# A change to a kernel

A Trainium2 kernel in raw Bass. Each change is traced through the code before it is run; then its result is given, and at the end why.

## The inputs

The reference program's inputs, by name, type and shape:

~~~text
x: float32 [1, 2048, 256]
ctx_768: float32 [1, 1601, 192]
mask_BxS2_bf1: bool [1, 1601]
L0_xattn_g_norm: float32 [256]
L0_xattn_null_kv: float32 [2, 64]
L0_xattn_Wq: float32 [256, 1024]
L0_xattn_Wkv: float32 [192, 2048]
L0_xattn_Wout: float32 [1024, 256]
L0_xattn_g_out: float32 [256]
L0_ffn_k0: bool [512, 1024]
L0_ffn_k1: bool [1024, 1024]
L0_ffn_k2: bool [1024, 256]
L0_ffn_s0: float32 []
L0_ffn_s1: float32 []
L0_ffn_s2: float32 []
~~~

## The kernel

This version passes the check below. Parts that the changes do not touch are left out, as marked.

~~~python
from contextlib import ExitStack
import concourse.bass as bass
from concourse import mybir
F32 = mybir.dt.float32
F32R = mybir.dt.float32r
U8 = mybir.dt.uint8
ALU = mybir.AluOpType
ACT = mybir.ActivationFunctionType
AX = mybir.AxisListType
P = 128
SEQ, DIM = 2048, 256
CTX, CDIM = 1601, 192
HEADS, HD = 16, 64
INNER = HEADS * HD
PAIRS = HEADS // 2
QT = SEQ // P
QB, QW = 4, 512
DC = DIM // P
KEYS = CTX + 1
KT = (KEYS + P - 1) // P
KPAD = KT * P
NULL_TILE, NULL_ROW = CTX // P, CTX % P
CAUG = CDIM + 2
C1 = CAUG - P
KCH = KPAD // 4
MXW = 402
MXH = 2 * MXW
FF = 1024
FK = FF // P
EPS = 1e-5
SCALE = float(HD) ** -0.5
MASKED = -30000.0
STEPS = QB * KT
RING = 4
CREDIT = 4
assert STEPS % RING == 0 and 4 * MXW >= KEYS and 4 * MXW <= KPAD and KPAD % 4 == 0
L_STEPS = {qb: KT * (qb + 1) + 2 for qb in range(QB - 1)}
# ... lines 38 to 52 left out
        steps = [s for s in range(SA_FIRST, SA_LAST + 1) if s not in busy]
# ... lines 54 to 71 left out
    def queries(c):
        return [("XT", 2 * c), next(values), ("XT", 2 * c + 1), next(values), ("Q", c), next(values)]
# ... lines 74 to 97 left out
CT_N = (KT + 1) // 2
XT_N = QT // 2
V_FIRST = 7
SA_FIRST, SA_LAST = 10, 47
C_STEP = 30
PLAN_FIRST, FIRST_N = plan_side(True, False)
PLAN, SIDE_N = plan_side(False, False)
PLAN_LAST, LAST_N = plan_side(False, True)
C_JOBS = [n for jobs in PLAN_LAST.values() for n, job in jobs if job[0] == "C"]
HEAD, HEAD_N = plan_head()
BEFORE_1 = HEAD_N + FIRST_N
TOTAL_N = BEFORE_1 + (PAIRS - 2) * SIDE_N + LAST_N
assert SIDE_N % 2 == 0 and TOTAL_N % 2 == 0
def gpsimd_sums(g, s, last):
    if g == 0:
        return True
    return s % 3 == 0 if last else SA_FIRST <= s <= SA_LAST + 2 and s % 2 == 0
def plan_chain():
    roots, steps = [], []
    for k in range(8):
        if k < 4:
            roots.append(("A", k))
            steps.append(("A1", k))
        if 1 <= k < 5:
            roots.append(("B", k - 1))
            steps += [("B1", k - 1), ("B2", k - 1), ("B3", k - 1), ("B4", k - 1)]
        if 2 <= k < 6:
            steps.append(("C1", k - 2))
    return {r: n for n, r in enumerate(roots)}, {s: n + 1 for n, s in enumerate(steps)}
SQ, ORDER = plan_chain()
CHAIN_N = len(ORDER)
def hi_rows(g):
    return slice(HD * g, HD * g + HD)
def lo_rows(g):
    return slice(HD * (1 - g), HD * (1 - g) + HD)
def shift_row(g):
    return HD * (1 - g)
def consumed(s):
    return (KT - 1) * (s // KT) + max(s % KT, 1)
def xattn_ffn_kernel(nc, x, ctx_in, mask, g_norm, null_kv, wq, wkv, wout, g_out, k0, k1, k2, s0, s1, s2, out):
    v_dram = nc.dram_tensor("v_scratch", [PAIRS, P, KT, P], F32, kind="Internal").ap()
    o_dram = nc.dram_tensor("o_scratch", [PAIRS, P, SEQ], F32, kind="Internal").ap()
    with ExitStack() as es:
        def psum(name, shape):
            return es.enter_context(nc.psum_tensor(name, shape, F32))
        def sem(name):
            return es.enter_context(nc.semaphore(name))
        start = (nc.sbuf_base + 63) // 64 * 64
        at = {"": start}
        def sb(name, shape, dt=F32, region=""):
            size = 1
            for n in shape[1:]:
                size *= n
            size = (size * (1 if dt == U8 else 4) + 63) // 64 * 64
            t = nc.alloc_sbuf_tensor_at(name, shape, dt, offset=at[region])
            at[region] += size
            return t
        ident = sb("ident", [P, P])
        ones = sb("ones", [P, HD])
        epscol = sb("epscol", [P, 1])
        minus_half = sb("minus_half", [P, 4])
# ... lines 159 to 170 left out
        def operands(u):
            for g in range(2):
                qdup[u].append(sb(f"qdup{u}{g}", [P, SEQ], F32R))
                qrest[u].append(sb(f"qrest{u}{g}", [P, SEQ], F32R))
                khl[u].append(sb(f"khl{u}{g}", [P, KPAD], F32R))
                krest[u].append(sb(f"krest{u}{g}", [P, KPAD], F32R))
# ... lines 177 to 210 left out
        k1raw = sb("k1raw", [P, FK, FF], U8, region="tail0")
        k2raw = sb("k2raw", [P, FK, DIM], U8, region="tail0")
        otb = sb("otb", [P, PAIRS, QW], region="tail0")
        xres = sb("xres", [P, QT, DIM], region="tail0")
# ... lines 215 to 220 left out
        ysb = [sb(f"ysb{r}", [P, DIM], region="tail1") for r in range(2)]
        w1 = sb("w1", [P, FK, FF], F32R, region="tail1")
        yhi = sb("yhi", [P, DC, QW], F32R, region="tail1")
        ylo = sb("ylo", [P, DC, QW], F32R, region="tail1")
        h0hi = sb("h0hi", [P, FK, QW], F32R, region="tail1")
        h0lo = sb("h0lo", [P, FK, QW], F32R, region="tail1")
        h1hi = sb("h1hi", [P, FK, QW], F32R, region="tail1")
        h1lo = sb("h1lo", [P, FK, QW], F32R, region="tail1")
        hf = [sb(f"hf{r}", [P, QW], region="tail1") for r in range(2)]
        fT = [sb(f"fT{m}", [P, QW], region="tail1") for m in range(DC)]
        attn = [sb(f"attn{r}", [P, DIM], region="small") for r in range(2)]
        obuf = [sb(f"obuf{r}", [P, DIM], region="tail1") for r in range(2)]
        cst = [sb(f"cst{r}", [P, 2, 6], region="small") for r in range(2)]
        cmv = [sb(f"cmv{r}", [P, 2, 2], region="small") for r in range(2)]
        csd = [sb(f"csd{r}", [P, 2], region="small") for r in range(2)]
        crs = [sb(f"crs{r}", [P, 2], region="small") for r in range(2)]
        y0 = sb("y0", [P, 4, DIM], region="vp0")
        y0st = sb("y0st", [P, 4, 6], region="vp0")
        y0mv = [sb(f"y0mv{r}", [P, 4, 2], region="vp0") for r in range(2)]
        y0var = [sb(f"y0var{r}", [P, 4], region="vp0") for r in range(2)]
        y0rs = [sb(f"y0rs{r}", [P, 4], region="vp0") for r in range(2)]
# ... lines 242 to 247 left out
        ps_t = ps_o
        ps_f = [ps_side[0][:, 0, :], ps_side[0][:, 1, :], ps_side[1][:, 1, :]]
# ... lines 250 to 273 left out
        pv_done = sem("pv_done")
# ... lines 275 to 278 left out
        o_stored = [sem(f"o_stored{r}") for r in range(2)]
        ld_tail, ld_raw, ot_loaded = sem("ld_tail"), sem("ld_raw"), sem("ot_loaded")
        s2_made, w_small_made, w1_made = sem("s2_made"), sem("w_small_made"), sem("w1_made")
        y0_stats, y0_var, y0_root = sem("y0_stats"), sem("y0_var"), sem("y0_root")
        y0_step, y0_made, half_made = sem("y0_step"), sem("y0_made"), sem("half_made")
        c_made, c_free = sem("c_made"), sem("c_free")
        t_made, t_free = sem("t_made"), sem("t_free")
        f_made, f_free = sem("f_made"), sem("f_free")
        h_made, h_free = sem("h_made"), sem("h_free")
        split_step = sem("split_step")
        cv_made, csd_made = sem("cv_made"), sem("csd_made")
        cstep = sem("cstep")
        stood = sem("stood")
        y_made, yhi_made, y_split = sem("y_made"), sem("yhi_made"), sem("y_split")
        fT_made = sem("fT_made")
        res_made = sem("res_made")
        out_stored = [sem(f"out_stored{r}") for r in range(2)]
        block = es.enter_context(nc.Block())
        def slot_of(j, pair):
            if pair is None:
                return j % 2, j // 2
            if isinstance(pair[0], int) and pair[0] == 0:
                j += HEAD_N
                return j % 2, j // 2
            j += BEFORE_1
            return j % 2, j // 2 + (pair[0] - 1) * (SIDE_N // 2)
        FIRST_PAIR, LAST_PAIR = (0, 0, 0), (PAIRS - 1, (PAIRS - 1) // 2, (PAIRS - 1) % 2)
        def after(pair):
            if pair is None:
                return FIRST_PAIR
            n, half, u = pair
            return n + 1, half + u, 1 - u
        def pair_loop(eng, body):
            body(FIRST_PAIR, PLAN_FIRST, True, False)
            with eng.Fori(0, PAIRS // 2 - 1) as it:
                body((2 * it + 1, it, 1), PLAN, False, False)
                body((2 * it + 2, it + 1, 0), PLAN, False, False)
            body(LAST_PAIR, PLAN_LAST, False, True)
        def turns_before(b):
            return 0 if isinstance(b, int) and b == 0 else 8 * b - 4
        def add_tile(eng, n, s, g):
            qb, kt = s // KT, s % KT
            a = acc[g][qb % 2][:, :]
            eng.wait_ge(p_made[g], 1 + STEPS * n + s + 1)
            eng.wait_ge(sum_done[g], CREDIT + (KT - 1) * (QB * n + qb) + kt - 1)
            so_far = prob[g][(s - 1) % RING][:, :] if kt == 1 else a
            eng.tensor_tensor(a, so_far, prob[g][s % RING][:, :], ALU.add).then_inc(sum_done[g], 1)
        def load_pair_weights(eng, n, u):
            c = n * P
            eng.dma_start(wqp[u][:, :, :], wq[:, bass.ds(c, P)].rearrange("(c p) n -> p c n", p=P)).then_inc(w_loaded[u], 16)
            eng.dma_start(wkp0[u][:, :], wkv[0:P, bass.ds(c, P)]).then_inc(w_loaded[u], 16)
            eng.dma_start(wkp1[u][0:CDIM - P, :], wkv[P:CDIM, bass.ds(c, P)]).then_inc(w_loaded[u], 16)
        @block.sync
        def _(sp):
# ... lines 333 to 353 left out
            def store_v(kt):
                sp.wait_ge(vh_free, 2 * (kt + 1))
                sp.dma_start(v_dram[:, :, kt, :].rearrange("r p d -> p r d"),
                             vsb[kt % 2][:, :].rearrange("p (r d) -> p r d", d=P)).then_inc(v_stored[kt % 2], 16)
            def copy_k(n, u):
                sp.wait_ge(k_hi, 8 * n + 8)
                for g in range(2):
                    sp.dma_start(krest[u][g][hi_rows(g), :].bitcast(F32), khl[u][g][hi_rows(g), :].bitcast(F32)).then_inc(k_copied, 16)
            def copy_q(n, u, cols, chunks, copied):
                sp.wait_ge(q_hi, 8 * n + 2 * chunks)
                for g in range(2):
                    sp.dma_start(qdup[u][g][lo_rows(g), cols].bitcast(F32), qdup[u][g][hi_rows(g), cols].bitcast(F32)).then_inc(copied, 16)
            def set_shift(n, u, g):
                sp.wait_ge(row_made[g], n + 1)
                r = shift_row(g)
                sp.dma_start(qrest[u][g][r:r + 1, :].bitcast(F32),
                             rowbuf[g][:, :].bitcast(F32)).then_inc(shift_set, 16)
            for _, job in HEAD:
# ... lines 372 to 384 left out
                elif job[0] == "MX":
                    set_shift(0, 0, 1)
            def load_ot(b):
                sp.dma_start(otb[:, :, :], o_dram[:, :, bass.ds(b * QW, QW)].rearrange("k p q -> p k q")).then_inc(ot_loaded, 16)
            def body(pair, plan, first, last):
                n, half, u = pair
                nn, nhalf, nu = after(pair)
                def store_o(n, qb):
                    sp.wait_ge(norm_done, 2 + 4 * n + qb + 1)
                    sp.dma_start(o_dram[n, :, qb * QW:(qb + 1) * QW], onorm[qb % 2][:, :]).then_inc(o_stored[qb % 2], 16)
                if not last:
                    if not first:
# ... lines 397 to 399 left out
                    if not first:
                        store_o(n - 1, QB - 1)
                        sp.wait_ge(pv_done, CREDIT + STEPS * n)
                    sp.dma_start(vp[nu][:, :, :], v_dram[nn]).then_inc(v_loaded, 16)
                    copy_q(nn, nu, slice(0, SEQ), 4, q_copied)
                else:
                    store_o(n - 1, QB - 1)
                    sp.wait_ge(pv_done, CREDIT + STEPS * n)
                    sp.dma_start(k0raw[:, :, :], k0.rearrange("(c p) n -> p c n", p=P)).then_inc(ld_raw, 16)
                    sp.dma_start(k2raw[:, :, :], k2.rearrange("(c p) n -> p c n", p=P)).then_inc(ld_raw, 16)
                    sp.dma_start(k1raw[:, :, :], k1.rearrange("(c p) n -> p c n", p=P)).then_inc(ld_raw, 16)
                    sp.dma_start(wo_sb[:, :, :], wout.rearrange("(c p) n -> p c n", p=P)).then_inc(ld_tail, 16)
                    sp.dma_start(xres[:, :, :], x[0].rearrange("(t p) d -> p t d", p=P)).then_inc(ld_tail, 16)
                    sp.dma_start(gout[:, :], g_out.unsqueeze(0).broadcast_to([P, DIM])).then_inc(ld_tail, 16)
                store_o(n, 0)
                if not last:
# ... lines 416 to 418 left out
                else:
                    sp.wait_ge(o_stored[0], 16 * 2 * PAIRS)
                    load_ot(0)
                store_o(n, 1)
                store_o(n, 2)
                if not last:
                    set_shift(nn, nu, 1)
                else:
                    store_o(n, 3)
            pair_loop(sp, body)
            def store_out(b):
                for t in range(4):
                    sp.wait_ge(res_made, 4 * b + t + 1)
                    sp.dma_start(out[0, bass.ds(b * QW + t * P, P), :], obuf[t % 2][:, :]).then_inc(out_stored[t % 2], 16)
            sp.wait_ge(o_stored[1], 16 * 2 * PAIRS)
            sp.wait_ge(y0_var, 2)
            load_ot(1)
            for r in range(2):
                sp.wait_ge(o_stored[r], 16 * (1 + 2 * PAIRS))
            with sp.Fori(0, QB - 2) as b:
                sp.wait_ge(c_made, 4 * b + 4)
                load_ot(b + 2)
                store_out(b)
            store_out(QB - 2)
            store_out(QB - 1)
            for r in range(2):
                sp.wait_ge(out_stored[r], 16 * (1 + 2 * QB))
        @block.gpsimd
        def _(gp):
            gp.memset(ctxA[:, NULL_TILE, :], 0.0).then_inc(clear_ctx, 1)
            gp.memset(mask8[:, :], 0).then_inc(clear_ctx, 1)
            gp.memset(ident[:, :], 0.0).then_inc(ident_made, 1)
            gp.wait_ge(ident_made, 1)
# ... lines 452 to 456 left out
            gp.wait_ge(clear_ctx, 2)
            gp.memset(wv1[CDIM - P:C1, :], 0.0).then_inc(init, 1)
            for u in range(2):
                gp.memset(wkp1[u][CDIM - P:C1, :], 0.0).then_inc(init, 1)
            gp.wait_ge(init, 4)
            gp.memset(epscol[:, :], EPS)
            gp.memset(minus_half[:, :], -0.5).then_inc(half_made, 1)
            gp.memset(eps2col[:, :], EPS * EPS).then_inc(init, 1)
            gp.memset(ctxA[:, 0:NULL_TILE, CDIM + 1:CAUG], 0.0).then_inc(null_set, 1)
# ... lines 466 to 469 left out
            def clear_operands(u):
                gp.wait_ge(init, 5 + 6 * u)
                gp.wait_ge(null_set, 2)
                for g in range(2):
                    gp.wait_ge(init, 5 + 6 * u + 2 * g)
                    gp.memset(qrest[u][g][lo_rows(g), :].bitcast(F32), 0.0).then_inc(init, 1)
                    gp.memset(krest[u][g][lo_rows(g), :].bitcast(F32), 0.0).then_inc(init, 1)
                gp.wait_ge(init, 9 + 6 * u)
                for g in range(2):
                    gp.wait_ge(init, 9 + 6 * u + g)
                    r = shift_row(g)
                    gp.memset(krest[u][g][r:r + 1, :].bitcast(F32), 1.0).then_inc(init, 1)
# ... lines 482 to 489 left out
            def body(pair, plan, first, last):
                n, half, u = pair
                def normalise(n, qb):
                    gp.wait_ge(rec_made, 4 * n + qb + 1)
                    gp.wait_ge(o_copied, 2 + 4 * n + qb + 1)
                    gp.wait_ge(o_stored[qb % 2], 16 * (1 + 2 * n + qb // 2))
                    gp.tensor_tensor(onorm[qb % 2][:, :], oraw[qb % 2][:, :], rec[qb % 2][:, :],
                                     ALU.mult).then_inc(norm_done, 1)
                for s in range(STEPS):
                    for g in range(2):
# ... lines 500 to 506 left out
                    if last and s in (C_STEP + 4, C_STEP + 8):
                        r = (s - C_STEP - 4) // 4
                        gp.wait_ge(half_made, 1)
                        gp.wait_ge(y0_var, 2 + r)
                        gp.tensor_scalar(y0var[r][:, :], y0mv[r][:, :, 1], EPS, None, ALU.add).then_inc(y0_root, 1)
                        gp.wait_ge(y0_root, 2 * r + 1)
                        gp.tensor_tensor(y0rs[r][:, :], y0var[r][:, :], minus_half[:, :], ALU.pow).then_inc(y0_root, 1)
                if last:
                    normalise(n, QB - 1)
            gp.sem_inc(norm_done, 2)
            gp.sem_inc(o_stored[0], 16)
            gp.sem_inc(o_stored[1], 16)
            gp.sem_inc(sum_done[0], CREDIT)
            pair_loop(gp, body)
            gp.wait_ge(ld_raw, 48)
            gp.wait_ge(pv_done, CREDIT + STEPS * PAIRS)
            for k in range(FK):
                gp.tensor_scalar(w1[:, k, :], k1raw[:, k, :], 2.0, -1.0, ALU.mult, ALU.add).then_inc(w1_made, 1)
        @block.scalar
        def _(act):
            act.sem_inc(o_copied, 2)
            act.sem_inc(p_made[0], 1)
            act.sem_inc(p_made[1], 1)
            act.sem_inc(f_free, 3)
            def wait_side(j, pair):
                slot, before = slot_of(j, pair)
                act.wait_ge(side_made[slot], before + 1)
                return slot
            def side(j, job, pair):
                nxt, _, nu = after(pair)
                if job[0] == "K":
                    if job[1] == 0 and pair is not None:
                        for r in range(2):
                            act.wait_ge(v_stored[r], 16 * ((KT + 1 - r) // 2))
                        act.wait_ge(keybias_made, 2)
                    slot = wait_side(j, pair)
                    cols = slice(job[1] * KCH, (job[1] + 1) * KCH)
                    for g in range(2):
                        act.activation(khl[nu][g][hi_rows(g), cols], ps_side[slot][hi_rows(g), 0, 0:KCH],
                                       ACT.Copy).then_inc(k_hi, 1)
                elif job[0] == "Q":
                    slot = wait_side(j, pair)
                    cols = slice(job[1] * QW, (job[1] + 1) * QW)
                    for g in range(2):
                        act.activation(qdup[nu][g][hi_rows(g), cols], ps_side[slot][hi_rows(g), 0, :],
                                       ACT.Copy).then_inc(q_hi, 1)
                elif job[0] == "MX":
                    slot = wait_side(j, pair)
                    g = job[1]
                    act.wait_ge(shift_set, 32 * nxt)
                    act.activation(rowbuf[g][:, :], ps_side[slot][0:QT, 0, 0:P], ACT.Copy,
                                   scale=-1.0).then_inc(row_made[g], 1)
                    act.wait_ge(row_made[g], nxt + 1)
                    act.sem_inc(side_free[slot], 1)
            def evac_v(h):
                kt, half = h // 2, h % 2
                act.wait_ge(vh_made, h + 1)
                if half == 0 and kt >= 2:
                    act.wait_ge(v_stored[kt % 2], 16 * (kt // 2))
                act.activation(vsb[kt % 2][:, half * 512:(half + 1) * 512], ps_o[h % 2][:, :],
                               ACT.Copy).then_inc(vh_free, 1)
            roots = iter(range(4))
            def root():
                c = next(roots)
                act.wait_ge(ln_var, c + 1)
                act.activation(sd[:, 4 * c:4 * c + 4], mv[:, 4 * c:4 * c + 4, 1], ACT.Sqrt, scale=1.0 + EPS,
                               bias=eps2col[:, :]).then_inc(ln_sd, 1)
            act.wait_ge(init, 5)
            for n, job in HEAD:
                if job[0] == "CT":
# ... lines 577 to 580 left out
                    act.activation(cT0[:, cols], ps_s[i % 2][:, 0:tiles * P], ACT.Copy)
                    act.activation(cT1[:, cols], ps_s[i % 2][0:C1, 2 * P:(2 + tiles) * P], ACT.Copy).then_inc(tr_free, 1)
                    if i >= CT_N - 2:
                        root()
# ... lines 585 to 601 left out
            def body(pair, plan, first, last):
                n, half, u = pair
                def copy_o(n, qb):
                    act.wait_ge(pv_done, CREDIT + STEPS * n + KT * (qb + 1))
                    act.wait_ge(norm_done, 4 * n + qb + 1)
                    act.activation(oraw[qb % 2][:, :], ps_o[qb % 2][:, :], ACT.Copy).then_inc(o_copied, 1)
                for s in range(STEPS):
                    kt = s % KT
                    freed = consumed(s - RING) + CREDIT if s >= RING else consumed(STEPS + s - RING) + CREDIT - (KT - 1) * QB
                    for g in range(2):
                        act.wait_ge(s_made[g], STEPS * n + s + 1)
                        act.wait_ge(pv_done, STEPS * n + s + 1)
                        act.wait_ge(sum_done[g], (KT - 1) * QB * n + freed)
                        act.activation(prob[g][s % RING][:, :], ps_s[g][:, :], ACT.Exp,
                                       bias=keybias[:, kt:kt + 1], scale=SCALE).then_inc(p_made[g], 1)
                    for j, job in plan[s]:
                        side(j, job, pair)
                    if kt == 0 and s:
                        copy_o(n, s // KT - 1)
                    if s == 0 and not first:
                        copy_o(n - 1, QB - 1)
                if last:
                    copy_o(n, QB - 1)
            act.wait_ge(keybias_made, 2)
            pair_loop(act, body)
            def sqrt(i, r, n):
                act.wait_ge(cv_made, n + 1)
                act.activation(csd[i % 2][:, r:r + 1], cmv[i % 2][:, r, 1:2], ACT.Sqrt, bias=epscol[:, :]).then_inc(csd_made, 1)
            def round_y(b, t):
                act.wait_ge(t_made, turns_before(b) + t + 1)
                act.activation(yhi[:, :, t * P:(t + 1) * P], ps_t[t % 2][:, 0:DIM].rearrange("p (c q) -> p c q", c=DC),
                               ACT.Copy).then_inc(yhi_made, 1)
            def chain(b, k):
                if k < 4:
                    sqrt(k, 0, 8 * (b - 1) + SQ[("A", k)])
                if 1 <= k < 5:
                    sqrt(k - 1, 1, 8 * (b - 1) + SQ[("B", k - 1)])
                if 4 <= k < 8:
                    round_y(b, k - 4)
            for t in range(4):
                round_y(0, t)
            def relu(b, j, scale):
                act.wait_ge(f_made, 18 * b + j + 1)
                act.wait_ge(h_free, 16 * b + j + 1)
                act.activation(hf[j % 2][:, :], ps_f[j % 3], ACT.Relu, scale=scale).then_inc(h_made, 1)
                act.wait_ge(h_made, 16 * b + j + 1)
                act.sem_inc(f_free, 1)
            def tail(b, with_next):
                for m in range(8):
                    relu(b, m, scol[:, 0:1])
                for m in range(8):
                    if with_next:
                        chain(b + 1, m)
                    relu(b, 8 + m, scol[:, 1:2])
                for m in range(DC):
                    j = 16 + m
                    act.wait_ge(f_made, 18 * b + j + 1)
                    act.activation(fT[m][:, :], ps_f[j % 3], ACT.Copy, scale=s2x8[:, :]).then_inc(fT_made, 1)
                    act.wait_ge(fT_made, DC * b + m + 1)
                    act.sem_inc(f_free, 1)
# ... lines 662 to 667 left out
        def _(dve):
# ... lines 669 to 679 left out
            dve.wait_ge(null_set, 2)
            dve.tensor_scalar(ctxA[:, :, CDIM], m13[:, :], -1.0, 1.0, ALU.mult, ALU.add).then_inc(flag_made, 1)
            dve.tensor_tensor(keybias[:, :], m13[:, :], ctxA[:, :, CDIM + 1], ALU.add).then_inc(keybias_made, 1)
            dve.wait_ge(keybias_made, 1)
            dve.tensor_scalar(keybias[:, :], keybias[:, :], -1.0, -MASKED, ALU.add, ALU.mult).then_inc(keybias_made, 1)
            dve.wait_ge(gT_made, 1)
            dve.tensor_copy(gcol[:, :], ps_o[1][:, 0:DC]).then_inc(gcol_made, 1)
# ... lines 687 to 691 left out
            def statistics(c):
                dve.wait_ge(ld_x[c], 16)
                for t in range(4 * c, 4 * c + 4):
                    dve.bn_stats(st[:, t, :], xs[:, t, :]).then_inc(ln_stats, 1)
                dve.wait_ge(ln_stats, 4 * (c + 1))
                for t in range(4 * c, 4 * c + 4):
                    got = dve.bn_aggr(mv[:, t, :], st[:, t, :])
                got.then_inc(ln_var, 1)
            def normalise(c):
                dve.wait_ge(ln_sd, c + 1)
                dve.reciprocal(rs[:, 4 * c:4 * c + 4], sd[:, 4 * c:4 * c + 4]).then_inc(ln_rs, 1)
                dve.wait_ge(ln_rs, c + 1)
                dve.wait_ge(ln_var, c + 1)
                for t in range(4 * c, 4 * c + 4):
                    dve.tensor_scalar(xs[:, t, :], xs[:, t, :], mv[:, t, 0:1], rs[:, t:t + 1],
                                      ALU.subtract, ALU.mult).then_inc(ln_out, 1)
            def side(j, job, pair):
                nxt, _, nu = after(pair)
                slot, before = slot_of(j, pair)
                if job[0] in "KQ":
                    c = job[1]
                    if job[0] == "K":
                        w, hi, whole, rest, lo_done = KCH, khl, k_hi, khl, k_lo
                    else:
                        w, hi, whole, rest, lo_done = QW, qdup, q_hi, qrest, q_lo
                    cols = slice(c * w, (c + 1) * w)
                    for g in range(2):
                        dve.wait_ge(whole, 8 * nxt + 2 * c + g + 1)
                        rows = lo_rows(g) if job[0] == "K" else hi_rows(g)
                        last = dve.tensor_tensor(rest[nu][g][rows, cols], ps_side[slot][hi_rows(g), 0, 0:w],
                                                 hi[nu][g][hi_rows(g), cols].bitcast(F32), ALU.subtract)
                        last.then_inc(lo_done, 1)
                    dve.wait_ge(lo_done, 8 * nxt + 2 * c + 2)
                    dve.sem_inc(side_free[slot], 1)
                elif job[0] == "SA":
                    _, g, qt, half = job
                    dve.wait_ge(side_made[slot], before + 1)
                    dve.reduce_max(mxh[:, g, qt, half:half + 1], ps_side[slot][:, :, 0:MXW], AX.XY).then_inc(side_free[slot], 1)
                    if (qt, half) == (QT - 1, 1):
                        dve.wait_ge(side_free[slot], before + 1)
                        dve.reduce_max(mx[:, g, :], mxh[:, g, :, :], AX.X).then_inc(mx_made, 1)
                elif job[0] == "C":
                    dve.wait_ge(side_made[slot], before + 1)
                    dve.wait_ge(pv_done, CREDIT + STEPS * (PAIRS - 1))
                    for t in range(2 * job[1], 2 * job[1] + 2):
                        dve.bn_stats(y0st[:, t, :], ps_side[slot][:, t % 2, 0:DIM]).then_inc(y0_stats, 1)
                    dve.wait_ge(y0_stats, 2 * job[1] + 2)
                    for t in range(2 * job[1], 2 * job[1] + 2):
                        got = dve.bn_aggr(y0mv[0][:, t, :], y0st[:, t, :])
                    got.then_inc(y0_var, 1)
                elif job[0] in ("L", "LP"):
                    qb = job[1]
                    block = 4 * (pair[0] - 1 if job[0] == "LP" else pair[0]) + qb
                    dve.wait_ge(side_made[slot], before + 1)
                    dve.wait_ge(norm_done, block + 1)
                    dve.reciprocal(rec[qb % 2][:, :], ps_side[slot][:, 0, :]).then_inc(rec_made, 1)
                    dve.wait_ge(rec_made, block + 1)
                    dve.sem_inc(side_free[slot], 1)
# ... lines 750 to 759 left out
            def attn_block_0():
                dve.wait_ge(y0_root, 2)
                dve.wait_ge(ld_tail, 48)
                for i in range(2):
                    slot, before = slot_of(C_JOBS[i], LAST_PAIR)
                    for t in range(2 * i, 2 * i + 2):
                        dve.tensor_scalar(y0[:, t, :], ps_side[slot][:, t % 2, 0:DIM], y0mv[0][:, t, 0:1], y0rs[0][:, t:t + 1],
                                          ALU.subtract, ALU.mult).then_inc(y0_step, 1)
                for i in range(2):
                    slot, before = slot_of(C_JOBS[i], LAST_PAIR)
                    dve.wait_ge(y0_step, 2 * i + 2)
                    dve.sem_inc(side_free[slot], 1)
                for t in range(4):
                    dve.tensor_tensor(y0[:, t, :], y0[:, t, :], gout[:, :], ALU.mult).then_inc(y0_step, 1)
                dve.wait_ge(y0_step, 8)
                dve.tensor_tensor(xres[:, 0:4, :], xres[:, 0:4, :], y0[:, :, :], ALU.add).then_inc(y0_step, 1)
                dve.wait_ge(y0_step, 9)
                for t in range(4):
                    dve.bn_stats(y0st[:, t, :], xres[:, t, :]).then_inc(y0_stats, 1)
                dve.wait_ge(y0_stats, 8)
                for t in range(4):
                    got = dve.bn_aggr(y0mv[1][:, t, :], y0st[:, t, :])
                got.then_inc(y0_var, 1)
            def body(pair, plan, first, last):
                n, half, u = pair
                for s in range(STEPS):
                    for j, job in plan[s]:
                        side(j, job, pair)
                    if s % KT and not gpsimd_sums(1, s, last):
                        add_tile(dve, n, s, 1)
                    if last and s == C_STEP + 4:
                        attn_block_0()
                    if last and s == C_STEP + 8:
                        dve.wait_ge(y0_root, 4)
                        for t in range(4):
                            dve.tensor_scalar(y0[:, t, :], xres[:, t, :], y0mv[1][:, t, 0:1], y0rs[1][:, t:t + 1],
                                              ALU.subtract, ALU.mult).then_inc(y0_made, 1)
                    if last and s == 20:
                        dve.wait_ge(ld_raw, 48)
                        dve.wait_ge(ld_g, 48)
                        dve.tensor_tensor(w0[:, :, :], k0raw[:, 0:DC, :], k0raw[:, DC:2 * DC, :], ALU.subtract).then_inc(w_small_made, 1)
                        dve.tensor_scalar(w2[:, :, :], k2raw[:, :, :], 2.0, -1.0, ALU.mult, ALU.add).then_inc(w_small_made, 1)
                        dve.tensor_scalar(s2x8[:, :], scol[:, 2:3], 8.0, None, ALU.mult).then_inc(s2_made, 1)
            pair_loop(dve, body)
            def chain(b, k):
                base = CHAIN_N * (b - 1)
                def step(instruction, key):
                    instruction.then_inc(cstep, 1)
                    dve.wait_ge(cstep, base + ORDER[key])
                if k < 4:
                    i = k
                    dve.wait_ge(c_made, 4 * (b - 1) + i + 1)
                    step(dve.bn_stats(cst[i % 2][:, 0, :], ps_c[i % 2][:, 0:DIM]), ("A1", i))
                    dve.sem_inc(stood, 1)
                    dve.bn_aggr(cmv[i % 2][:, 0, :], cst[i % 2][:, 0, :]).then_inc(cv_made, 1)
                if 1 <= k < 5:
                    i = k - 1
                    dve.wait_ge(csd_made, 8 * (b - 1) + SQ[("A", i)] + 1)
                    step(dve.reciprocal(crs[i % 2][:, 0:1], csd[i % 2][:, 0:1]), ("B1", i))
                    dve.tensor_scalar(attn[i % 2][:, :], ps_c[i % 2][:, 0:DIM], cmv[i % 2][:, 0, 0:1], crs[i % 2][:, 0:1],
                                      ALU.subtract, ALU.mult).then_inc(c_free, 1)
                    dve.wait_ge(c_free, 2 + 4 * (b - 1) + i + 1)
                    step(dve.tensor_tensor(attn[i % 2][:, :], attn[i % 2][:, :], gout[:, :], ALU.mult), ("B2", i))
                    xr = xres[:, bass.ds(4 * b + i, 1), :].rearrange("p a d -> p (a d)")
                    step(dve.tensor_tensor(xr, xr, attn[i % 2][:, :], ALU.add), ("B3", i))
                    dve.sem_inc(stood, 1)
                    step(dve.bn_stats(cst[i % 2][:, 1, :], xr), ("B4", i))
                    dve.sem_inc(stood, 1)
                    dve.bn_aggr(cmv[i % 2][:, 1, :], cst[i % 2][:, 1, :]).then_inc(cv_made, 1)
                if 2 <= k < 6:
                    i = k - 2
                    dve.wait_ge(csd_made, 8 * (b - 1) + SQ[("B", i)] + 1)
                    step(dve.reciprocal(crs[i % 2][:, 1:2], csd[i % 2][:, 1:2]), ("C1", i))
                    xr = xres[:, bass.ds(4 * b + i, 1), :].rearrange("p a d -> p (a d)")
                    if i >= 2:
                        dve.wait_ge(t_made, turns_before(b) + i - 1)
                    dve.tensor_scalar(ysb[i % 2][:, :], xr, cmv[i % 2][:, 1, 0:1], crs[i % 2][:, 1:2],
                                      ALU.subtract, ALU.mult).then_inc(y_made, 1)
                if 4 <= k < 8:
                    rest_of_y(b, k - 4)
            def rest_of_y(b, t):
                dve.wait_ge(yhi_made, 4 * b + t + 1)
                dve.tensor_tensor(ylo[:, :, t * P:(t + 1) * P], ps_t[t % 2][:, 0:DIM].rearrange("p (c q) -> p c q", c=DC),
                                  yhi[:, :, t * P:(t + 1) * P].bitcast(F32), ALU.subtract).then_inc(y_split, 1)
                dve.wait_ge(y_split, 4 * b + t + 1)
                dve.sem_inc(t_free, 1)
            dve.wait_ge(pv_done, CREDIT + STEPS * PAIRS)
            for i in range(4):
                rest_of_y(0, i)
            side(*PLAN_LAST[STEPS][0], LAST_PAIR)
            def split(b, j):
                hi, lo = (h0hi, h0lo) if j < 8 else (h1hi, h1lo)
                dve.wait_ge(h_made, 16 * b + j + 1)
                dve.tensor_copy(hi[:, j % 8, :], hf[j % 2][:, :]).then_inc(split_step, 1)
                dve.wait_ge(split_step, 16 * b + j + 1)
                dve.tensor_tensor(lo[:, j % 8, :], hf[j % 2][:, :], hi[:, j % 8, :].bitcast(F32),
                                  ALU.subtract).then_inc(h_free, 1)
            def tail(b, with_next):
                for j in range(2, 8):
                    split(b, j)
                for j in range(8):
                    if with_next:
                        chain(b + 1, j)
                    split(b, 8 + j)
                if with_next:
                    for j in range(2):
                        split(b + 1, j)
                for t in range(4):
                    dve.wait_ge(t_made, 8 * b + (8 if with_next else 4) + t + 1)
                    dve.wait_ge(out_stored[t % 2], 16 * (1 + 2 * b + t // 2))
                    xr = xres[:, bass.ds(4 * b + t, 1), :].rearrange("p a d -> p (a d)")
                    dve.tensor_tensor(obuf[t % 2][:, :], ps_t[t % 2][:, 0:DIM], xr, ALU.add).then_inc(res_made, 1)
                    dve.wait_ge(res_made, 4 * b + t + 1)
                    dve.sem_inc(t_free, 1)
            for j in range(2):
                split(0, j)
            with dve.Fori(0, QB - 1) as b:
                tail(b, True)
            tail(QB - 1, False)
        @block.tensor
        def _(pe):
# ... lines 881 to 900 left out
            def side(j, job, pair):
                nxt, nhalf, nu = after(pair)
                slot, before = slot_of(j, pair)
                if not (pair is None and before == 0):
                    pe.wait_ge(side_free[slot], before)
                ps = ps_side[slot]
                if job[0] == "K":
                    if job[1] == 0:
                        pe.wait_ge(w_loaded[nu], 48 * (nhalf + 1))
                    cols = slice(job[1] * KCH, (job[1] + 1) * KCH)
                    pe.matmul(ps[:, 0, 0:KCH], wkp0[nu][:, :], cT0[:, cols], start=True, stop=False)
                    pe.matmul(ps[:, 0, 0:KCH], wkp1[nu][:, :], cT1[:, cols], start=False, stop=True).then_inc(side_made[slot], 1)
                elif job[0] == "Q":
                    if pair is None:
                        pe.wait_ge(tr_free, CT_N + 2 * job[1] + 2)
                    cols = slice(job[1] * QW, (job[1] + 1) * QW)
                    for c in range(DC):
                        last = pe.matmul(ps[:, 0, :], wqp[nu][:, c, :], xT[:, c, cols], start=(c == 0), stop=(c == DC - 1))
                    last.then_inc(side_made[slot], 1)
                elif job[0] == "SA":
                    _, g, qt, half = job
                    if pair is None and qt % 4 == 0 and half == 0:
                        pe.wait_ge(q0_copied[qt // 4], 32)
                    elif (g, qt, half) == (0, 0, 0):
                        pe.wait_ge(q_copied, 32 * nxt)
                    if (g, qt, half) == (0, 0, 0):
                        pe.wait_ge(k_lo, 8 * (nxt + 1))
                    for j in range(2):
                        cols = slice(half * MXH + j * MXW, half * MXH + (j + 1) * MXW)
                        last = pe.matmul(ps[:, j, 0:MXW], qdup[nu][g][:, qt * P:(qt + 1) * P], khl[nu][g][:, cols],
                                         start=True, stop=True)
                    last.then_inc(side_made[slot], 1)
                elif job[0] == "C":
                    if job[1] == 0:
                        pe.wait_ge(ot_loaded, 16)
                        pe.wait_ge(ld_tail, 48)
                    for t in range(2 * job[1], 2 * job[1] + 2):
                        for k in range(PAIRS):
                            last = pe.matmul(ps[:, t % 2, 0:DIM], otb[:, k, t * P:(t + 1) * P], wo_sb[:, k, :],
                                             start=(k == 0), stop=(k == PAIRS - 1))
                    last.then_inc(side_made[slot], 1)
                elif job[0] == "MX":
                    g = job[1]
                    pe.wait_ge(mx_made, 2 * nxt + g + 1)
                    pe.transpose(ps[0:QT, 0, 0:P], mx[:, g, :], ident[:, :]).then_inc(side_made[slot], 1)
                else:
                    qb = job[1]
                    block = QB * (pair[0] - 1 if job[0] == "LP" else pair[0]) + qb
                    for g in range(2):
                        pe.wait_ge(sum_done[g], CREDIT + (KT - 1) * (block + 1))
                        last = pe.matmul(ps[g * HD:(g + 1) * HD, 0, :], ones[:, :], acc[g][qb % 2][:, :], start=True, stop=True)
                    last.then_inc(side_made[slot], 1)
# ... lines 953 to 983 left out
            def values(n, u, s):
                qb, kt = s // KT, s % KT
                if kt == 0:
                    pe.wait_ge(o_copied, 4 * n + qb + 1)
                for g in range(2):
                    pe.wait_ge(p_made[g], 1 + STEPS * n + s + 1)
                    last = pe.matmul(ps_o[qb % 2][hi_rows(g), :], vp[u][:, kt, hi_rows(g)], prob[g][s % RING][:, :],
                                     start=(kt == 0), stop=(kt == KT - 1))
                last.then_inc(pv_done, 1)
# ... lines 993 to 1020 left out
            def project_out(b, t):
                if t == 0:
                    pe.wait_ge(ot_loaded, 16 * (b + 1))
                pe.wait_ge(c_free, 4 * (b - 1) + t + 1)
                for k in range(PAIRS):
                    last = pe.matmul(ps_c[t % 2][:, 0:DIM], otb[:, k, t * P:(t + 1) * P], wo_sb[:, k, :],
                                     start=(k == 0), stop=(k == PAIRS - 1))
                last.then_inc(c_made, 1)
            def turn_y(b, t, tile):
                pe.wait_ge(t_free, turns_before(b) + t + 1)
                for c in range(DC):
                    last = pe.transpose(ps_t[t % 2][:, c * P:(c + 1) * P], tile[:, c * P:(c + 1) * P], ident[:, :])
                last.then_inc(t_made, 1)
            def chain(b, k):
                if k < 4:
                    project_out(b, k)
                else:
                    t = k - 4
                    pe.wait_ge(y_made, 4 * (b - 1) + t + 1)
                    turn_y(b, t, ysb[t % 2])
# ... lines 1041 to 1049 left out
            def layer(b, j, weights, m, hi, lo, depth, inputs_split=None):
                pe.wait_ge(f_free, 18 * b + j + 1)
                for k in range(depth):
                    if inputs_split is not None:
                        pe.wait_ge(h_free, 2 + inputs_split + k + 1)
                    for part in (hi, lo):
                        last = pe.matmul(ps_f[j % 3], weights[:, k, m * P:(m + 1) * P], part[:, k, :],
                                         start=(k == 0 and part is hi), stop=(k == depth - 1 and part is lo))
                last.then_inc(f_made, 1)
            def first_tiles(b):
                pe.wait_ge(y_split, 4 * b + 4)
                for m in range(2):
                    layer(b, m, w0, m, yhi, ylo, DC)
            def tail(b, with_next):
                for m in range(2, 8):
                    layer(b, m, w0, m, yhi, ylo, DC)
                pe.wait_ge(w1_made, FK)
                for m in range(8):
                    if with_next:
                        chain(b + 1, m)
                    layer(b, 8 + m, w1, m, h0hi, h0lo, FK, 16 * b if m == 0 else None)
                for m in range(DC):
                    layer(b, 16 + m, w2, m, h1hi, h1lo, FK, 16 * b + 8 if m == 0 else None)
                if with_next:
                    first_tiles(b + 1)
                pe.wait_ge(fT_made, DC * (b + 1))
                for t in range(4):
                    pe.wait_ge(t_free, 8 * b + (8 if with_next else 4) + t + 1)
                    for c in range(DC):
                        last = pe.transpose(ps_t[t % 2][:, c * P:(c + 1) * P], fT[c][:, t * P:(t + 1) * P], ident[:, :])
                    last.then_inc(t_made, 1)
# ... lines 1081 to 1084 left out
_INS = ["x", "ctx_768", "mask_BxS2_bf1", "L0_xattn_g_norm", "L0_xattn_null_kv", "L0_xattn_Wq", "L0_xattn_Wkv",
        "L0_xattn_Wout", "L0_xattn_g_out", "L0_ffn_k0", "L0_ffn_k1", "L0_ffn_k2", "L0_ffn_s0", "L0_ffn_s1", "L0_ffn_s2"]
def kernel(**inputs):
# ... lines 1088 to 1092 left out
    for name in _INS:
# ... lines 1094 to 1097 left out
        args.append(nc.dram_tensor(f"in_{name}", a.shape, mybir.dt.from_np(a.dtype), kind="ExternalInput").ap())
    out = nc.dram_tensor("out", (1, SEQ, DIM), F32, kind="ExternalOutput").ap()
# ... lines 1100 to 1103 left out
~~~

## The check

Each version is built for the chip and then run in the instruction-level simulator with its race detector on. The run must end, and the outputs must be finite and agree with the reference within bounds. A version can fail by a data race, a semaphore race, a deadlock, NaN or inf, wrong values, a read of memory that it has not written, or a refusal by the build. The simulator fills memory that was never written with NaN and refuses most reads of bytes that still belong to an earlier tile.

## Change 1, to the kernel above

~~~diff
--- before.py
+++ after.py
@@ -109,9 +109,11 @@
 TOTAL_N = BEFORE_1 + (PAIRS - 2) * SIDE_N + LAST_N
 assert SIDE_N % 2 == 0 and TOTAL_N % 2 == 0
 def gpsimd_sums(g, s, last):
+    if last:
+        return s < STEPS - 3 if g == 0 else C_STEP <= s < C_STEP + 10 and s % 2 == 0
     if g == 0:
         return True
-    return s % 3 == 0 if last else SA_FIRST <= s <= SA_LAST + 2 and s % 2 == 0
+    return SA_FIRST <= s <= SA_LAST + 2 and s % 2 == 0
 def plan_chain():
     roots, steps = [], []
     for k in range(8):
@@ -120,9 +122,7 @@
             steps.append(("A1", k))
         if 1 <= k < 5:
             roots.append(("B", k - 1))
-            steps += [("B1", k - 1), ("B2", k - 1), ("B3", k - 1), ("B4", k - 1)]
-        if 2 <= k < 6:
-            steps.append(("C1", k - 2))
+            steps += [("B2", k - 1), ("B3", k - 1), ("B4", k - 1)]
     return {r: n for n, r in enumerate(roots)}, {s: n + 1 for n, s in enumerate(steps)}
 SQ, ORDER = plan_chain()
 CHAIN_N = len(ORDER)
@@ -229,10 +229,10 @@
         hf = [sb(f"hf{r}", [P, QW], region="tail1") for r in range(2)]
         fT = [sb(f"fT{m}", [P, QW], region="tail1") for m in range(DC)]
         attn = [sb(f"attn{r}", [P, DIM], region="small") for r in range(2)]
-        obuf = [sb(f"obuf{r}", [P, DIM], region="tail1") for r in range(2)]
+        obuf = [sb(f"obuf{r}", [P, 2, DIM], region="tail1") for r in range(2)]
         cst = [sb(f"cst{r}", [P, 2, 6], region="small") for r in range(2)]
         cmv = [sb(f"cmv{r}", [P, 2, 2], region="small") for r in range(2)]
-        csd = [sb(f"csd{r}", [P, 2], region="small") for r in range(2)]
+        cve = [sb(f"cve{r}", [P, 2], region="small") for r in range(2)]
         crs = [sb(f"crs{r}", [P, 2], region="small") for r in range(2)]
         y0 = sb("y0", [P, 4, DIM], region="vp0")
         y0st = sb("y0st", [P, 4, 6], region="vp0")
@@ -286,7 +286,7 @@
         f_made, f_free = sem("f_made"), sem("f_free")
         h_made, h_free = sem("h_made"), sem("h_free")
         split_step = sem("split_step")
-        cv_made, csd_made = sem("cv_made"), sem("csd_made")
+        cv_made, cve_made, crs_made = sem("cv_made"), sem("cve_made"), sem("crs_made")
         cstep = sem("cstep")
         stood = sem("stood")
         y_made, yhi_made, y_split = sem("y_made"), sem("yhi_made"), sem("y_split")
@@ -424,15 +424,16 @@
                 if not last:
                     set_shift(nn, nu, 1)
                 else:
+                    sp.wait_ge(y0_var, 2)
+                    sp.wait_ge(o_stored[1], 16 * 2 * PAIRS)
+                    load_ot(1)
                     store_o(n, 3)
             pair_loop(sp, body)
             def store_out(b):
-                for t in range(4):
-                    sp.wait_ge(res_made, 4 * b + t + 1)
-                    sp.dma_start(out[0, bass.ds(b * QW + t * P, P), :], obuf[t % 2][:, :]).then_inc(out_stored[t % 2], 16)
-            sp.wait_ge(o_stored[1], 16 * 2 * PAIRS)
-            sp.wait_ge(y0_var, 2)
-            load_ot(1)
+                for h in range(2):
+                    sp.wait_ge(res_made, 4 * b + 2 * h + 2)
+                    sp.dma_start(out[0, bass.ds(b * QW + h * 2 * P, 2 * P), :].rearrange("(t p) d -> p t d", p=P),
+                                 obuf[h][:, :, :]).then_inc(out_stored[h], 16)
             for r in range(2):
                 sp.wait_ge(o_stored[r], 16 * (1 + 2 * PAIRS))
             with sp.Fori(0, QB - 2) as b:
@@ -442,7 +443,7 @@
             store_out(QB - 2)
             store_out(QB - 1)
             for r in range(2):
-                sp.wait_ge(out_stored[r], 16 * (1 + 2 * QB))
+                sp.wait_ge(out_stored[r], 16 * (1 + QB))
         @block.gpsimd
         def _(gp):
             gp.memset(ctxA[:, NULL_TILE, :], 0.0).then_inc(clear_ctx, 1)
@@ -512,16 +513,30 @@
                         gp.wait_ge(y0_root, 2 * r + 1)
                         gp.tensor_tensor(y0rs[r][:, :], y0var[r][:, :], minus_half[:, :], ALU.pow).then_inc(y0_root, 1)
                 if last:
-                    normalise(n, QB - 1)
+                    gp.wait_ge(ld_raw, 48)
+                    gp.wait_ge(pv_done, CREDIT + STEPS * PAIRS)
+                    for k in range(FK):
+                        gp.tensor_scalar(w1[:, k, :], k1raw[:, k, :], 2.0, -1.0, ALU.mult, ALU.add).then_inc(w1_made, 1)
+                        if k == 2:
+                            normalise(n, QB - 1)
             gp.sem_inc(norm_done, 2)
             gp.sem_inc(o_stored[0], 16)
             gp.sem_inc(o_stored[1], 16)
             gp.sem_inc(sum_done[0], CREDIT)
             pair_loop(gp, body)
-            gp.wait_ge(ld_raw, 48)
-            gp.wait_ge(pv_done, CREDIT + STEPS * PAIRS)
-            for k in range(FK):
-                gp.tensor_scalar(w1[:, k, :], k1raw[:, k, :], 2.0, -1.0, ALU.mult, ALU.add).then_inc(w1_made, 1)
+            def root(i, r, n):
+                gp.wait_ge(cv_made, n + 1)
+                gp.tensor_tensor(cve[i % 2][:, r:r + 1], cmv[i % 2][:, r, 1:2], epscol[:, :], ALU.add).then_inc(cve_made, 1)
+                gp.wait_ge(cve_made, n + 1)
+                gp.tensor_tensor(crs[i % 2][:, r:r + 1], cve[i % 2][:, r:r + 1], minus_half[:, 0:1], ALU.pow).then_inc(crs_made, 1)
+            def roots(b):
+                for k in range(5):
+                    if k < 4:
+                        root(k, 0, 8 * (b - 1) + SQ[("A", k)])
+                    if k >= 1:
+                        root(k - 1, 1, 8 * (b - 1) + SQ[("B", k - 1)])
+            with gp.Fori(0, QB - 1) as b:
+                roots(b + 1)
         @block.scalar
         def _(act):
             act.sem_inc(o_copied, 2)
@@ -624,18 +639,11 @@
                     copy_o(n, QB - 1)
             act.wait_ge(keybias_made, 2)
             pair_loop(act, body)
-            def sqrt(i, r, n):
-                act.wait_ge(cv_made, n + 1)
-                act.activation(csd[i % 2][:, r:r + 1], cmv[i % 2][:, r, 1:2], ACT.Sqrt, bias=epscol[:, :]).then_inc(csd_made, 1)
             def round_y(b, t):
                 act.wait_ge(t_made, turns_before(b) + t + 1)
                 act.activation(yhi[:, :, t * P:(t + 1) * P], ps_t[t % 2][:, 0:DIM].rearrange("p (c q) -> p c q", c=DC),
                                ACT.Copy).then_inc(yhi_made, 1)
             def chain(b, k):
-                if k < 4:
-                    sqrt(k, 0, 8 * (b - 1) + SQ[("A", k)])
-                if 1 <= k < 5:
-                    sqrt(k - 1, 1, 8 * (b - 1) + SQ[("B", k - 1)])
                 if 4 <= k < 8:
                     round_y(b, k - 4)
             for t in range(4):
@@ -643,6 +651,8 @@
             def relu(b, j, scale):
                 act.wait_ge(f_made, 18 * b + j + 1)
                 act.wait_ge(h_free, 16 * b + j + 1)
+                if j % 2:
+                    act.activation((h0hi if j < 8 else h1hi)[:, j % 8, :], ps_f[j % 3], ACT.Relu, scale=scale)
                 act.activation(hf[j % 2][:, :], ps_f[j % 3], ACT.Relu, scale=scale).then_inc(h_made, 1)
                 act.wait_ge(h_made, 16 * b + j + 1)
                 act.sem_inc(f_free, 1)
@@ -785,8 +795,9 @@
                 for s in range(STEPS):
                     for j, job in plan[s]:
                         side(j, job, pair)
-                    if s % KT and not gpsimd_sums(1, s, last):
-                        add_tile(dve, n, s, 1)
+                    for g in range(2):
+                        if s % KT and not gpsimd_sums(g, s, last):
+                            add_tile(dve, n, s, g)
                     if last and s == C_STEP + 4:
                         attn_block_0()
                     if last and s == C_STEP + 8:
@@ -814,8 +825,7 @@
                     dve.bn_aggr(cmv[i % 2][:, 0, :], cst[i % 2][:, 0, :]).then_inc(cv_made, 1)
                 if 1 <= k < 5:
                     i = k - 1
-                    dve.wait_ge(csd_made, 8 * (b - 1) + SQ[("A", i)] + 1)
-                    step(dve.reciprocal(crs[i % 2][:, 0:1], csd[i % 2][:, 0:1]), ("B1", i))
+                    dve.wait_ge(crs_made, 8 * (b - 1) + SQ[("A", i)] + 1)
                     dve.tensor_scalar(attn[i % 2][:, :], ps_c[i % 2][:, 0:DIM], cmv[i % 2][:, 0, 0:1], crs[i % 2][:, 0:1],
                                       ALU.subtract, ALU.mult).then_inc(c_free, 1)
                     dve.wait_ge(c_free, 2 + 4 * (b - 1) + i + 1)
@@ -828,8 +838,7 @@
                     dve.bn_aggr(cmv[i % 2][:, 1, :], cst[i % 2][:, 1, :]).then_inc(cv_made, 1)
                 if 2 <= k < 6:
                     i = k - 2
-                    dve.wait_ge(csd_made, 8 * (b - 1) + SQ[("B", i)] + 1)
-                    step(dve.reciprocal(crs[i % 2][:, 1:2], csd[i % 2][:, 1:2]), ("C1", i))
+                    dve.wait_ge(crs_made, 8 * (b - 1) + SQ[("B", i)] + 1)
                     xr = xres[:, bass.ds(4 * b + i, 1), :].rearrange("p a d -> p (a d)")
                     if i >= 2:
                         dve.wait_ge(t_made, turns_before(b) + i - 1)
@@ -850,8 +859,9 @@
             def split(b, j):
                 hi, lo = (h0hi, h0lo) if j < 8 else (h1hi, h1lo)
                 dve.wait_ge(h_made, 16 * b + j + 1)
-                dve.tensor_copy(hi[:, j % 8, :], hf[j % 2][:, :]).then_inc(split_step, 1)
-                dve.wait_ge(split_step, 16 * b + j + 1)
+                if j % 2 == 0:
+                    dve.tensor_copy(hi[:, j % 8, :], hf[j % 2][:, :]).then_inc(split_step, 1)
+                    dve.wait_ge(split_step, 8 * b + j // 2 + 1)
                 dve.tensor_tensor(lo[:, j % 8, :], hf[j % 2][:, :], hi[:, j % 8, :].bitcast(F32),
                                   ALU.subtract).then_inc(h_free, 1)
             def tail(b, with_next):
@@ -861,16 +871,16 @@
                     if with_next:
                         chain(b + 1, j)
                     split(b, 8 + j)
+                for t in range(4):
+                    dve.wait_ge(t_made, 8 * b + (8 if with_next else 4) + t + 1)
+                    dve.wait_ge(out_stored[t // 2], 16 * (1 + b))
+                    xr = xres[:, bass.ds(4 * b + t, 1), :].rearrange("p a d -> p (a d)")
+                    dve.tensor_tensor(obuf[t // 2][:, t % 2, :], ps_t[t % 2][:, 0:DIM], xr, ALU.add).then_inc(res_made, 1)
+                    dve.wait_ge(res_made, 4 * b + t + 1)
+                    dve.sem_inc(t_free, 1)
                 if with_next:
                     for j in range(2):
                         split(b + 1, j)
-                for t in range(4):
-                    dve.wait_ge(t_made, 8 * b + (8 if with_next else 4) + t + 1)
-                    dve.wait_ge(out_stored[t % 2], 16 * (1 + 2 * b + t // 2))
-                    xr = xres[:, bass.ds(4 * b + t, 1), :].rearrange("p a d -> p (a d)")
-                    dve.tensor_tensor(obuf[t % 2][:, :], ps_t[t % 2][:, 0:DIM], xr, ALU.add).then_inc(res_made, 1)
-                    dve.wait_ge(res_made, 4 * b + t + 1)
-                    dve.sem_inc(t_free, 1)
             for j in range(2):
                 split(0, j)
             with dve.Fori(0, QB - 1) as b:
~~~

### Trace

1. Hunks in order.
- `gpsimd_sums`: the last pair splits the sums differently, using `acc`, `prob`, `sum_done`.
- `plan_chain`: B1 and C1 leave; `ORDER` and `CHAIN_N` shrink.
- `obuf` becomes [P,2,DIM] in tail1; `csd` is replaced by `cve`.
- Semaphores: `csd_made` goes; `cve_made` and `crs_made` come.
- Sync: `load_ot(1)` moves before `store_o(n, 3)`; `store_out` issues two DMAs per block; the final count changes.
- GpSimd: `w1` moves into the last body around `normalise`; `root`/`roots` are added.
- Scalar: `sqrt` leaves; odd `relu` also writes `h0hi`/`h1hi`.
- Vector: adds for both g; reciprocals leave; odd splits skip the copy; the output loop moves before the next block's first splits.

2. Sums. KT = 13, STEPS = 52. In other pairs g = 0 returns True, so Vector adds only g = 1 there. In the last pair GpSimd takes g = 0 for s < 49, and Vector takes 49, 50, 51 (kt 10, 11, 12). For g = 1 GpSimd takes 30, 32, 34, 36, 38. Each add waits `CREDIT + (KT - 1) * (QB * n + qb) + kt - 1`, exactly the count after its predecessor, so two producers of one semaphore are chained. Vector at s = 49 waits for GpSimd's s = 48; s = 50 waits on its own previous increment. GpSimd's call of `add_tile` is in left-out lines.

3. Can the new split deadlock with the roots at s = 34? GpSimd at 34 needs Vector's g = 1 add of 33, issued before `attn_block_0`. It then produces `y0_root` 2, for which `attn_block_0` waits. GpSimd's 36 needs Vector's 35, which follows that block. At 38 GpSimd needs `y0_var` 3, made by `attn_block_0`, and Vector's 37; Vector at 38 then waits for `y0_root` 4. No cycle. Vector's g = 1 starts at s = 14, 27, 40 overwrite an `acc` that PE read in an L job (steps 15 and 28 for the blocks of this pair). `p_made` implies `s_made`, which PE issues later, and the skill's PSUM page says matmuls complete in program order. That closes the reuse.

4. `plan_chain`. Steps are now A1 four times and B2, B3, B4 four times: 16. Trip k = 0 gives A1(0) = 1; k = 1 gives A1(1) = 2, B2(0) = 3, B3 = 4, B4 = 5; the last, k = 4, gives B2(3) = 14 to B4 = 16. Vector executes that order, so base 16*(b-1) agrees.

5. Roots. `SQ` is A0, A1, B0, A2, B1, A3, B2, B3; GpSimd's `roots` walks the same order and Vector increments `cv_made` in it. For b = 1: A0 waits 1, B3 waits 8; the next block starts at 9. `cve_made` rises once per root, so the pow waits for its own add, which also closes the Pool-to-Pool dependency. Operands are [P,1] in SBUF, legal for GpSimd; pow with `minus_half` there is already a form in the code. `epscol` is set by GpSimd before the memset carrying `half_made`, waited on in the last body. The value is (var + EPS)^-0.5, what sqrt and reciprocal gave.

6. Does GpSimd overwrite `crs` while Vector reads it? A2's write of `crs[0][:,0]` waits for `cv_made` of A2 at k = 2; Vector waited on `c_free` for the A0 use at k = 1. B2's write of `crs[0][:,1]` follows Vector's bn_aggr at k = 3, after the `ysb` scaling of i = 0 at k = 2 in the same strict FIFO, with a waited A1(3) step between. `cmv` and `cve` reuse at i + 2 follows Vector's wait on `crs_made` for i. The removed reciprocal's wait on `cstep` is replaced by `crs_made`, which also orders bn_aggr before the mean read.

7. `load_ot(1)`. `o_stored[1]` at 256 is credit 16 plus 15 stores; the sixteenth is not issued yet, so no other increment can meet it. `y0_var` 2 means both C jobs have read `otb`. Sync reaches it after `store_o(n, 2)`, well after C_STEP, and nothing in C needs `store_o(n, 3)`. Later `load_ot(2)` still waits for all stores and `c_made`.

8. Output. Block 0: Vector t = 0, 1 fill `obuf[0]`, t = 2, 3 fill `obuf[1]`; Sync waits `res_made` 2 and 4, then 4b + 2h + 2. Rows are (t p), matching `[:, t, :]`. `out_stored[h]` gains one DMA per block; Vector waits 16*(1+b), which at b = 0 is the credit the old formula also needed (its increment is left out). At b = 3 it needs 64; the final wait is 80 = credit + 4. One transfer per semaphore is in flight at a time.

9. Moved Vector loop: does a path from PE need `split(b+1, 0)` first? PE's `first_tiles(b+1)` needs `y_split` from the chain and `f_free`; index 18 needs item 16 freed, by the fT copy. Scalar reaches that after relu 15, whose `h_free` needs only split 13. The transposes then need `fT_made` and `t_free`, from this very loop. Scalar's relu(b+1, 0) and (b+1, 1) proceed on the two `h_free` credits. No cycle.

10. Odd relu. Scalar writes `hi[:, j % 8]` then `hf`; `h_made` sits on the second. Scalar is strict FIFO, so both have landed. Vector subtracts after `h_made`; PE reads after `h_free`. Old readers: PE's previous-block layers precede the `f_made` awaited, and Vector's old subtraction is covered by `h_free`. The F32R output from PSUM on Scalar matches `yhi`. Even splits count 8*b + j//2 + 1: j = 0 gives 1, j = 14 gives 8, next block 9. `ps_f` is released only after `h_made`.

11. Moved `w1`. It waits for `ld_raw` 48 and all `pv_done`, so scores and values on PE are over. After k = 2, `normalise` waits for `rec_made` 32, made by Vector after `rest_of_y`, none of which needs `w1`. What does `w1` overlay? Three slices now precede the last L job, which reads `acc`. The tail1 origin and the placement of `acc` and `prob` are in left-out lines, so this stays open. The 2 KiB growth of `obuf` has the same unseen limit.

12. Forecast. Every printed count and order closes. The riskiest new access is the early `w1` write, held by `gp.wait_ge(pv_done, CREDIT + STEPS * PAIRS)`; next is Scalar's write of `h0hi`, closed by `f_made` and `h_free`. What remains is an overlay race in unseen lines. A pass is the likeliest result.

Verdict before the run: it passes the check (chance of passing: 75 in 100).

### Result

The version passed the check.

## Why change 1 passed

A near version deadlocked:

~~~text
DeadlockException: Deadlock detected!
simulate(): machine quiescent with 18 timeline(s) still parked — deadlock:
  The program has branches, so an instruction said to be still to come may never run.
  Core 0: PE is stuck at I-10751 (Matmult, kernel.py:959): sum_done0 (Sem159) is 385 and must be >= 388. Everything found on this core that adds to it has run; PL I-1878 (TensorTensor, kernel.py:325) is the last in program order.
  Core 0: SP is stuck at I-442 (DMACopy, kernel.py:394): norm_done (Sem163) is 33 and must be >= 34. PL I-1887 (TensorTensor, kernel.py:496) would add 1, but comes 1 instruction after I-1886, where PL is stuck.
[cut]
~~~

From that version to this one (the hunks that bear on the fault; 4 others are left out):

~~~diff
--- before.py
+++ after.py
@@ -795,6 +796,7 @@
                     for j, job in plan[s]:
                         side(j, job, pair)
-                    if s % KT and not gpsimd_sums(1, s, last):
-                        add_tile(dve, n, s, 1)
+                    for g in range(2):
+                        if s % KT and not gpsimd_sums(g, s, last):
+                            add_tile(dve, n, s, g)
                     if last and s == C_STEP + 4:
                         attn_block_0()
~~~

The easiest place to break is the handover of the last sums. `return s < STEPS - 3 if g == 0 ...` takes GpSimd off g = 0 at s = 49, 50 and 51 of the last pair. With KT = 13 these are kt 10, 11 and 12 of the last block, so three increments of `sum_done[0]` need another producer. The Vector body supplies them through `for g in range(2):` and `add_tile(dve, n, s, g)`. Each add waits for exactly its predecessor's count, so the two engines stay chained.

The near version has the new `gpsimd_sums` but keeps `add_tile(dve, n, s, 1)`, so nobody adds those three. The last L job waits for `CREDIT + (KT - 1) * (block + 1)` = 4 + 12 * 32 = 388. The message shows `sum_done0` at 385, three short, with every adder found having run. PE parks there, no sum reaches `dve.reciprocal`, and GpSimd is stuck one instruction before the multiply, likely on `rec_made`. `norm_done` stays at 2 + 31 = 33, while SP's last store needs 34.

The deciding rule comes from the code and the message: a step that one engine gives up must be taken by another, or the awaited count is never met. The four hunks left out of this diff are not printed, and the count of 385 against 388 is explained without them.

On a chip. No chip run of this version is shown, and a pass in the simulator leaves that open.

The trace in hindsight. The forecast was right. Step 2 decided it: it gives Vector s = 49, 50 and 51 of g = 0 and finds the count chained.

Step 9 is false in "index 18 needs item 16 freed, by the fT copy". The wait is for 19 with 3 credits, so 16 frees suffice, items 0 to 15, the last by relu 15; index 19 needs item 16. Its finding of no cycle survives.

Step 11 is false in "Three slices now precede the last L job": they precede `normalise`, and nothing printed orders them against that job.

Step 2's GpSimd call, step 8's starting credit and step 11's overlay rest on left-out lines. The pass settles the overlay and space doubts for the build and simulator only.

To carry over. When a change moves some iterations of a counted sum from one engine to another, list for each index which engine now issues it and check that the increments add up to the consumer's last wait.
